# A change to a kernel

A Trainium2 kernel in raw Bass. Each change is traced through the code before it is run; then its result is given, and at the end why.

## The reference

~~~python
import numpy as np
import jax
import jax.numpy as jnp
def _softmax(x, axis=-1):
    return jax.nn.softmax(x, axis=axis)
def _gelu(x):
    return jax.nn.gelu(x, approximate=True)
def _silu(x):
    return jax.nn.silu(x)
def _sigmoid(x):
    return jax.nn.sigmoid(x)
def _layernorm(x, axis=-1, eps=1e-05):
    m = jnp.mean(x, axis=axis, keepdims=True)
    v = jnp.var(x, axis=axis, keepdims=True)
    return (x - m) / jnp.sqrt(v + eps)
def _scatter_add(tgt, idx, src, axis=0):
    return tgt.at[idx].add(src)
def _segment_sum(src, seg, n):
    return jax.ops.segment_sum(src, seg, n)
kernel_name = 'mk_gnn_resnorm_d1_gnn_r8_366a8a'
def setup_inputs(seed: int=0):
    np.random.seed(seed)
    _w = jnp.asarray
    def _rec_inputs():
        import jax
        import jax.numpy as jnp
        _gk = jax.random.key(seed)
        x = -0.0003713 + 1 * jax.random.normal(jax.random.fold_in(_gk, 1), (6250, 256), jnp.float32)
        src = jax.random.randint(jax.random.fold_in(_gk, 2), (200000,), 0, 6250, jnp.int32)
        dst = jnp.minimum((6250 * jax.random.uniform(jax.random.fold_in(_gk, 3), (200000,)) ** 2.0).astype(jnp.int32), 49999)
        _o = jnp.argsort(dst, stable=True)
        src = src[_o]
        dst = dst[_o]
        edge_attr_16 = -0.000153872 + 1.00011 * jax.random.normal(jax.random.fold_in(_gk, 11), (200000, 16), jnp.float32)
        edge_attr_4 = 0.0007022 + 0.999661 * jax.random.normal(jax.random.fold_in(_gk, 12), (200000, 4), jnp.float32)
        return (x, src, dst, edge_attr_16, edge_attr_4)
    x, src, dst, edge_attr_16, edge_attr_4 = _rec_inputs()
    def _L0_gnn_setup():
        import jax, jax.numpy as jnp
        import numpy as np
        N, E, C, R, HID = (6250, 62500, 64, 16, 64)
        key = jax.random.key(seed)
        ks = jax.random.split(key, 24)
        g = lambda k, shape, s=1.0: jax.random.normal(k, shape, dtype=jnp.float32) * s
        cs = C ** (-0.5)
        inp = {'h': g(ks[0], (N, 4 * C)), 'edge_index': jax.random.randint(ks[1], (2, E), 0, N), 'edge_sh': g(ks[2], (E, 4)), 'edge_rbf': g(ks[3], (E, R)), 'W_up0': g(ks[4], (C, C), cs), 'W_up1': g(ks[5], (C, C), cs), 'M1': g(ks[6], (R, HID), R ** (-0.5)), 'M2': g(ks[7], (HID, HID), HID ** (-0.5)), 'M3': g(ks[8], (HID, HID), HID ** (-0.5)), 'M4': g(ks[9], (HID, 4 * C), HID ** (-0.5)), 'W_lin0': g(ks[10], (C, C), cs), 'W_lin1': g(ks[11], (C, C), cs), 'Wsc0': g(ks[12], (C, C), cs), 'Wsc1': g(ks[13], (C, C), cs), 'Wc0': g(ks[14], (C, 5)), 'Wc1': g(ks[15], (C, 4)), 'WB0': g(ks[16], (C, C), cs), 'WB1': g(ks[17], (C, C), cs), 'gamma0': jnp.ones((C,), jnp.float32), 'beta0': jnp.zeros((C,), jnp.float32), 'gamma1': jnp.ones((C,), jnp.float32)}
        return inp
    _L0_gnn_all = _L0_gnn_setup()
    _L0_gnn_in = {k: v for k, v in _L0_gnn_all.items() if k in ('W_up0', 'W_up1', 'M1', 'M2', 'M3', 'M4', 'W_lin0', 'W_lin1', 'Wsc0', 'Wsc1', 'Wc0', 'Wc1', 'WB0', 'WB1', 'gamma0', 'beta0', 'gamma1')}
    del _L0_gnn_all
    return {'x': x, 'src': src, 'dst': dst, 'edge_attr_16': edge_attr_16, 'edge_attr_4': edge_attr_4, 'L0_gnn_W_up0': _L0_gnn_in['W_up0'], 'L0_gnn_W_up1': _L0_gnn_in['W_up1'], 'L0_gnn_M1': _L0_gnn_in['M1'], 'L0_gnn_M2': _L0_gnn_in['M2'], 'L0_gnn_M3': _L0_gnn_in['M3'], 'L0_gnn_M4': _L0_gnn_in['M4'], 'L0_gnn_W_lin0': _L0_gnn_in['W_lin0'], 'L0_gnn_W_lin1': _L0_gnn_in['W_lin1'], 'L0_gnn_Wsc0': _L0_gnn_in['Wsc0'], 'L0_gnn_Wsc1': _L0_gnn_in['Wsc1'], 'L0_gnn_Wc0': _L0_gnn_in['Wc0'], 'L0_gnn_Wc1': _L0_gnn_in['Wc1'], 'L0_gnn_WB0': _L0_gnn_in['WB0'], 'L0_gnn_WB1': _L0_gnn_in['WB1'], 'L0_gnn_gamma0': _L0_gnn_in['gamma0'], 'L0_gnn_beta0': _L0_gnn_in['beta0'], 'L0_gnn_gamma1': _L0_gnn_in['gamma1']}
def reference(x, src, dst, edge_attr_16, edge_attr_4, L0_gnn_W_up0, L0_gnn_W_up1, L0_gnn_M1, L0_gnn_M2, L0_gnn_M3, L0_gnn_M4, L0_gnn_W_lin0, L0_gnn_W_lin1, L0_gnn_Wsc0, L0_gnn_Wsc1, L0_gnn_Wc0, L0_gnn_Wc1, L0_gnn_WB0, L0_gnn_WB1, L0_gnn_gamma0, L0_gnn_beta0, L0_gnn_gamma1):
    import jax
    import jax.numpy as jnp
    def _L0_gnn_ref(h, edge_index, edge_sh, edge_rbf, W_up0, W_up1, M1, M2, M3, M4, W_lin0, W_lin1, Wsc0, Wsc1, Wc0, Wc1, WB0, WB1, gamma0, beta0, gamma1):
        import jax, jax.numpy as jnp
        import numpy as np
        N, E, C, R, HID = (6250, 62500, 64, 16, 64)
        n = h.shape[0]
        h0 = h[:, :C]
        h1 = h[:, C:].reshape(n, C, 3)
        up0 = h0 @ W_up0
        up1 = jnp.einsum('ncx,cd->ndx', h1, W_up1)
        r = jax.nn.silu(edge_rbf @ M1)
        r = jax.nn.silu(r @ M2)
        r = jax.nn.silu(r @ M3)
        tpw = (r @ M4).reshape(-1, 4, C)
        snd, rcv = (edge_index[0], edge_index[1])
        x0 = up0[snd]
        x1 = up1[snd]
        sh0 = edge_sh[:, 0]
        sh1 = edge_sh[:, 1:]
        inv3 = 1.0 / jnp.sqrt(jnp.float32(3.0))
        m0e = tpw[:, 0] * x0 * sh0[:, None] + tpw[:, 3] * jnp.einsum('ecx,ex->ec', x1, sh1) * inv3
        m1e = tpw[:, 1][:, :, None] * x0[:, :, None] * sh1[:, None, :] + tpw[:, 2][:, :, None] * x1 * sh0[:, None, None]
        msg0 = jax.ops.segment_sum(m0e, rcv, num_segments=n)
        msg1 = jax.ops.segment_sum(m1e, rcv, num_segments=n)
        A0 = msg0 @ W_lin0
        A1 = jnp.einsum('ncx,cd->ndx', msg1, W_lin1)
        sc0 = h0 @ Wsc0
        sc1 = jnp.einsum('ncx,cd->ndx', h1, Wsc1)
        vv = jnp.sum(A1 * A1, -1)
        B0 = Wc0[:, 0] * A0 + Wc0[:, 1] * A0 * A0 + Wc0[:, 2] * vv + Wc0[:, 3] * A0 ** 3 + Wc0[:, 4] * A0 * vv
        B1 = (Wc1[:, 0] + Wc1[:, 1] * A0 + Wc1[:, 2] * A0 * A0 + Wc1[:, 3] * vv)[..., None] * A1
        o0 = B0 @ WB0 + sc0
        o1 = jnp.einsum('ncx,cd->ndx', B1, WB1) + sc1
        eps = jnp.float32(1e-05)
        mu = jnp.mean(o0, 0)
        xc = o0 - mu
        var = jnp.mean(xc * xc, 0)
        n0 = xc * jax.lax.rsqrt(var + eps) * gamma0 + beta0
        nrm1 = jnp.mean(jnp.sum(o1 * o1, -1) / 3.0, 0)
        n1 = o1 * (jax.lax.rsqrt(nrm1 + eps) * gamma1)[None, :, None]
        return jnp.concatenate([n0, n1.reshape(n, 3 * C)], -1)
    edge_index = jnp.stack([src, dst])
    x = _layernorm(x + _L0_gnn_ref(x, edge_index, edge_attr_4, edge_attr_16, L0_gnn_W_up0, L0_gnn_W_up1, L0_gnn_M1, L0_gnn_M2, L0_gnn_M3, L0_gnn_M4, L0_gnn_W_lin0, L0_gnn_W_lin1, L0_gnn_Wsc0, L0_gnn_Wsc1, L0_gnn_Wc0, L0_gnn_Wc1, L0_gnn_WB0, L0_gnn_WB1, L0_gnn_gamma0, L0_gnn_beta0, L0_gnn_gamma1), axis=-1)
    return x
_drawn_inputs = setup_inputs
def setup_inputs(seed=0):
    import zlib
    import numpy as np
    out = dict(_drawn_inputs(seed))
    spreads = {'L0_gnn_gamma0': (1.0, 0.2), 'L0_gnn_beta0': (0.0, 0.1), 'L0_gnn_gamma1': (1.0, 0.2)}
    factors = {'L0_gnn_Wsc0': 8.0, 'L0_gnn_Wsc1': 8.0}
    for name, (base, spread) in spreads.items():
        noise = np.random.default_rng([zlib.crc32(name.encode()), seed]).standard_normal(out[name].shape)
        drawn = base * np.exp(spread * noise) if base else spread * noise
        out[name] = jnp.asarray(drawn.astype(out[name].dtype))
    for name, factor in factors.items():
        out[name] = (out[name] * factor).astype(out[name].dtype)
    return out
~~~

## The kernel

This version passes the check below. Parts that the changes do not touch are left out, as marked.

~~~python
from contextlib import ExitStack
import concourse.bass as bass
from concourse import mybir
from concourse.alu_op_type import AluOpType as ALU
ACT = mybir.ActivationFunctionType
AX = mybir.AxisListType
F32 = mybir.dt.float32
I32 = mybir.dt.int32
BF16 = mybir.dt.bfloat16
P = 128
C = 64
J = 4
F = J * C
TG = 8
GE = TG * P
SLOTS = 4
BANKS = 4
STRIP = P // BANKS
NEAR = 24
REACH = 88
# ... lines 21 to 27 stand in the diff
class Shapes:
    def __init__(self, nodes, edges):
        self.nodes = nodes
        self.edges = edges
        self.tiles = -(-(nodes + REACH) // (2 * P))
        self.half = self.tiles * P
# ... lines 34 to 37 left out
        self.full_tiles = -(-edges // P)
        self.dump = self.rows
# ... lines 40 to 46 stand in the diff
def strip_of(bank):
    return STRIP * (first_tile(bank) // 2)
# ... lines 49 to 60 left out
def at_least(engine, semaphore, value):
    if isinstance(value, int) and value <= 0:
        return
    engine.wait_ge(semaphore, value)
def clear(engine, passed):
    engine.sem_inc(passed, 1)
# ... lines 67 to 81 stand in the diff
    looped(1, first, False)
    unrolled(first)
    looped(first + 1, final, True)
# ... lines 85 to 91 stand in the diff
    with engine.Fori(2, groups // SLOTS - 1) as i:
        for u in range(SLOTS):
# ... lines 94 to 96 left out
def in_pairs(engine, step, count, begin=0):
    last = count // 2 - 2
# ... lines 99 to 106 left out
def slot_of(i, u, ahead=0):
    return i + (u + ahead) // SLOTS, (u + ahead) % SLOTS
def build(nc, x_cm, edges_in, hand_in, dst_pt, dst_rows, first_dst, rbf_in, w_up_dram, table_dram, out, sz):
    G = sz.groups
    with ExitStack() as top:
        def sem(name):
            return top.enter_context(nc.semaphore(name))
        def keep(name, shape, dt=F32):
            return top.enter_context(nc.sbuf_tensor(name, shape, dt))
        up_dram = nc.dram_tensor("up_rows", (sz.rows, F), F32, kind="Internal").ap()
# ... lines 117 to 123 stand in the diff
        parts = {}
        for name, width in WEIGHT_PARTS:
            parts[name] = table[:, at:at + width]
            at += width
        w_m4 = parts["w_m4"]
        eps_col = keep("eps_col", [P, 1])
        lane_row = keep("lane_row", [P, P])
        lane_col = keep("lane_col", [P, 1])
        rel = keep("rel", [P, sz.edge_tiles], BF16)
        strip_at = keep("strip_at", [P, G])
        base_i = keep("base_i", [P, G], I32)
        misfit = keep("misfit", [1, 1], I32)
        edges = [keep(f"edges{s}", [P, 5 * TG]) for s in range(SLOTS)]
        idx = [edges[s][:, 0:TG].bitcast(I32) for s in range(SLOTS)]
        sh = [edges[s][:, TG:5 * TG].rearrange("p (t k) -> p t k", t=TG) for s in range(SLOTS)]
        rbf_slots = keep("rbf", [P, 4 * P])
        rbf = [rbf_slots[32 * s:32 * (s + 1), :] for s in range(SLOTS)]
        loaded = [sem(f"loaded{s}") for s in range(SLOTS)]
        table_in = sem("table_in")
        def load_edges(sp, g, u):
            sp.dma_start(edges[u][:, :], edges_in[bass.ds(g * P, P), :]).then_inc(loaded[u], 16)
            sp.dma_start(rbf[u], rbf_in[bass.ds(g * 32, 32), :]).then_inc(loaded[u], 16)
        with ExitStack() as ctx:
            def sb(name, shape, dt=F32):
                return ctx.enter_context(nc.sbuf_tensor(name, shape, dt))
            CH = 2
            chunks = [range(t, min(t + CH, sz.tiles)) for t in range(0, sz.tiles, CH)]
# ... lines 151 to 164 left out
            up_ps = [[ctx.enter_context(nc.psum_tensor(f"up_ps{s}_{q}", [P, J, 2, C], F32))
# ... lines 166 to 169 left out
            x_in = [sem(f"p1_x_in{k}") for k in range(len(chunks))]
# ... lines 171 to 177 left out
            block = ctx.enter_context(nc.Block())
            @block.sync
# ... lines 180 to 187 stand in the diff
                sp.dma_start(first_i[:, :, :].rearrange("p j g -> p (j g)"),
                             first_dst.to_broadcast([P, BANKS * G])).then_inc(dst_in, 16)
                sp.dma_start(table[:, :], table_dram).then_inc(table_in, 16)
                for k in range(2, len(chunks)):
# ... lines 192 to 194 left out
                for s in range(2):
                    sp.wait_ge(up_out[s], 16 * ((len(chunks) + 1 - s) // 2))
            @block.gpsimd
            def _(pool):
                nc.gpsimd.memset(identity[:, :], 0.0).then_inc(patterns, 1)
                nc.gpsimd.iota(lane_row_i[:, :], [[1, P]], base=0, channel_multiplier=0).then_inc(patterns, 1)
                nc.gpsimd.iota(lane_col_i[:, :], [[0, 1]], base=0, channel_multiplier=1).then_inc(patterns, 1)
                pool.wait_ge(patterns, 3)
                nc.gpsimd.affine_select(out=identity[:, :], in_=identity[:, :], compare_op=ALU.not_equal,
                                        fill=1.0, base=0, pattern=[[-1, P]],
                                        channel_multiplier=1).then_inc(patterns, 1)
                nc.gpsimd.memset(sums[:, :, :], 0.0).then_inc(patterns, 1)
                pool.wait_ge(patterns, 5)
            @block.scalar
            def _(act):
                def project(k):
                    s = k % 2
                    at_least(act, up_out[s], 16 * (k // 2))
                    for q, t in enumerate(chunks[k]):
                        act.wait_ge(up_done, t + 1)
                        nc.scalar.activation(up_sb[s][:, q, :, :, :].rearrange("p h j c -> p j h c"),
                                             up_ps[s][q][:, :, :, :], ACT.Copy).then_inc(copied, 1)
                    act.wait_ge(copied, chunks[k].stop)
                    act.dma_start(
                        up_dram[2 * P * chunks[k].start:2 * P * chunks[k].stop, :].rearrange("(q p) f -> p q f", p=P),
                        up_sb[s][:, 0:len(chunks[k]), :, :, :].rearrange("p q h j c -> p (q h) (j c)"),
                    ).then_inc(up_out[s], 16)
                for k in range(len(chunks)):
                    project(k)
            @block.vector
            def _(dve):
# ... lines 226 to 230 left out
                for h in range(2):
                    cols = slice(h * C, (h + 1) * C)
# ... lines 233 to 291 left out
            def _(pe):
                pe.wait_ge(w_up_in, 16)
                def project(k):
                    s = k % 2
                    pe.wait_ge(x_in[k], 16)
                    if k >= 2:
# ... lines 298 to 304 stand in the diff
                    project(k)
                pe.wait_ge(far_made, 1)
                nc.tensor.matmul(count_ps[:, :], ones[:, :], far[:, 0:1], start=True, stop=True).then_inc(counted, 1)
# ... lines 308 to 318 stand in the diff
    G = sz.groups
    def full(g):
        return min(TG, max(0, sz.full_tiles - g * TG)) if isinstance(g, int) else TG
    def tiles_of(g, b):
        return min(2, max(0, full(g) - first_tile(b)))
    w_m1, w_m2, w_m3, w_m4 = parts["w_m1"], parts["w_m2"], parts["w_m3"], parts["w_m4"]
    with ExitStack() as ctx:
        def sb(name, shape, dt=F32):
            return ctx.enter_context(nc.sbuf_tensor("near_" + name, shape, dt))
        def ps(name, shape):
            return ctx.enter_context(nc.psum_tensor("near_" + name, shape, F32))
        def sem(name):
            return ctx.enter_context(nc.semaphore("near_" + name))
# ... lines 332 to 339 left out
        shift = [sb(f"shift{s}", [P, REACH]) for s in range(2)]
# ... lines 341 to 352 left out
        gathered = [sem(f"gathered{s}") for s in range(SLOTS)]
# ... lines 354 to 361 left out
            sem(f"{name}_cleared") for name in ("gathers", "loads", "fetches"))
        hand_idx_in, by_hand = sem("hand_idx_in"), [sem(f"by_hand{s}") for s in range(2)]
# ... lines 364 to 370 stand in the diff
                g = SLOTS * i + u
                if not (isinstance(g, int) and g < SLOTS):
                    at_least(sp, prod_done, BANKS * (g - SLOTS + 1))
                    clear(sp, loads_cleared)
                    load_edges(sp, g, u)
# ... lines 376 to 385 stand in the diff
                    clear(sp, fetches_cleared)
                begin, end = bundle(q)
                _loads, rows = nc.values_load_multi_w_load_instructions(
                    hand_idx[0:1, begin:end], engines=(mybir.EngineType.SP,), min_val=0, max_val=sz.rows - 1,
                    skip_runtime_bounds_check_because="sources are rows of x, as for the gathers")
                for p, row in zip(range(begin, end), rows):
                    sp.dma_start(X[SLOTS - 1][p:p + 1, TG, :],
                                 up_dram[bass.ds(row, 1), :]).then_inc(by_hand[q % 2], 16)
            with path.fast(sp):
                run_steps(sp, step, sz, 0)
                sp.wait_ge(added, G)
        @block.gpsimd
        def _(pool):
            def step(i, u, k, m, r):
                g = SLOTS * i + u
                pool.wait_ge(loaded[u], 16 * n_in * (i + 1))
                at_least(pool, prod_done, BANKS * (g - SLOTS + 1))
                clear(pool, gathers_cleared)
                for t in range(full(g) - in_hand(u, m, r)):
                    pool.indirect_dma_start(
                        out=X[u][:, t, :], out_offset=None, in_=up_dram[:, :],
                        in_offset=bass.IndirectOffsetOnAxis(ap=idx[u][:, t:t + 1], axis=0),
                    ).then_inc(gathered[u], 16)
            with path.fast(pool):
                run_steps(pool, step, sz, 0)
        @block.tensor
        def _(pe):
# ... lines 413 to 469 left out
            def step(i, u, k, m, r):
# ... lines 471 to 473 left out
                ahead = not (static and g + 1 >= G)
                here = not (static and g >= G)
# ... lines 476 to 509 left out
        def _(act):
# ... lines 511 to 521 left out
            def step(i, u, k, m, r):
                g = SLOTS * i + u
                static = isinstance(g, int)
                ni, nu = slot_of(i, u, 1)
                if not (static and g + 1 >= G):
                    silu(0, ni, nu)
                    silu(1, ni, nu)
                    silu(2, ni, nu)
                if not (static and not 1 <= g <= G):
                    copy_strips(g - 1, (u - 1) % 2)
                if k is not None and u == 0:
                    node.take(act, k, 0, tile_ps, k)
                if k is not None and u == SLOTS - 1:
                    node.give(act, k, 0, tile_ps)
# ... lines 536 to 545 left out
        def _(dve):
            def make_hot(g, i, u):
# ... lines 548 to 554 left out
                nc.vector.tensor_tensor(hot[u % 2][:, :, :, :],
                                        marks.unsqueeze(2).to_broadcast([P, TG, 4, NEAR]),
                                        sh[u][:, :, :].unsqueeze(3).to_broadcast([P, TG, 4, NEAR]),
                                        ALU.mult).then_inc(hot_done, 1)
            def make_shift(g, u):
                at_least(dve, shifted, g - 1)
                nc.vector.tensor_tensor(shift[u % 2][:, :], lanes,
                                        strip_at[:, bass.ds(g, 1)].to_broadcast([P, REACH]),
                                        ALU.is_equal).then_inc(shift_done, 1)
            def products(g, i, u, m, r, b):
                n = tiles_of(g, b)
                if n == 0:
# ... lines 567 to 574 stand in the diff
                    for s in range(2):
                        dve.wait_ge(by_hand[s], 16 * hand_rows[s] * (m + 1))
                dve.wait_ge(mm4, BANKS * g + b + 1)
                nc.vector.tensor_tensor(prod[u % 2][:, t, 0::7, :], tpw_ps[b][:, 0:n, 0::3, :],
                                        X[u][:, from_t, 0:C].unsqueeze(2).to_broadcast([P, n, 2, C]), ALU.mult)
# ... lines 580 to 585 left out
            def add_nodes(g):
                first = dve.value_load(base_i[0:1, bass.ds(g, 1)], min_val=0, max_val=sz.rows - REACH)
                here = sums[:, :, bass.ds(first, REACH)]
# ... lines 589 to 591 left out
            def step(i, u, k, m, r):
                g = SLOTS * i + u
                static = isinstance(g, int)
                here = not (static and g >= G)
# ... lines 596 to 622 left out
def edges_any(nc, block, path, sz, up_dram, sums_dram, dst_pt, dst_rows, load_edges, idx, sh, rbf, loaded, parts,
              lane_col, base_i, sums):
    G = sz.groups
# ... lines 626 to 629 left out
    with ExitStack() as ctx:
        def sb(name, shape, dt=F32):
            return ctx.enter_context(nc.sbuf_tensor("any_" + name, shape, dt))
        def ps(name, shape):
            return ctx.enter_context(nc.psum_tensor("any_" + name, shape, F32))
        def sem(name):
            return ctx.enter_context(nc.semaphore("any_" + name))
# ... lines 637 to 643 left out
        scaled = [sb(f"scaled{s}", [P, TG, 2, C]) for s in range(2)]
# ... lines 645 to 652 left out
        before = sb("before", [P, TG, P], BF16)
# ... lines 654 to 668 left out
        gathered = [sem(f"gathered{s}") for s in range(SLOTS)]
# ... lines 670 to 688 left out
        def _(sp):
            def step(i, u):
                g = SLOTS * i + u
                at_least(sp, msg_done, g - SLOTS + 1)
                if not (isinstance(g, int) and g < SLOTS):
                    load_edges(sp, g, u)
                at_least(sp, rank_step, 4 * (g - 2) + 1)
                sp.dma_start(drow_i[:, u % 2, :],
                             dst_rows[bass.ds(g, 1), :].to_broadcast([P, GE])).then_inc(drow_in[u % 2], 16)
            with path.general(sp):
                sp.dma_start(dst_i, dst_pt).then_inc(dst_in, 16)
                sp.wait_ge(zeros_made, 1)
                per = sz.sum_rows // P
                sp.dma_start(sums_dram.rearrange("(p r) f -> p r f", p=P),
                             zeros[:, :].unsqueeze(1).to_broadcast([P, per, F])).then_inc(zeroed, 16)
# ... lines 704 to 711 stand in the diff
                if not (static and g >= G):
                    pool.wait_ge(loaded[u], 16 * n_in * (i + 1))
                    at_least(pool, msg_done, g - SLOTS + 1)
                    clear(pool, gathers_cleared)
                    for t in range(TG):
# ... lines 717 to 719 left out
                        ).then_inc(gathered[u], 16)
# ... lines 721 to 744 left out
        def _(pe):
# ... lines 746 to 774 left out
            def step(i, u):
# ... lines 776 to 778 left out
                ahead = not (static and g + 1 >= G)
                here = not (static and g >= G)
# ... lines 781 to 800 left out
        def _(act):
            def silu(layer, i, u):
# ... lines 803 to 805 left out
                bank = hid_ps[(u + layer % 2) % 2]
# ... lines 807 to 839 left out
            def step(i, u):
# ... lines 841 to 843 left out
                ahead = not (static and g + 1 >= G)
                here = not (static and g >= G)
# ... lines 846 to 881 left out
        def _(dve):
            def make_hot(g, i, u):
                dve.wait_ge(drow_in[u % 2], 16 * (2 * i + u // 2 + 1))
                at_least(dve, summed, TG * (g - 1))
                here = rel[:, bass.ds(g * TG, TG)].unsqueeze(2).to_broadcast([P, TG, P])
# ... lines 887 to 928 left out
            def step(i, u):
# ... lines 930 to 933 left out
                ahead = not (static and g + 1 >= G)
# ... lines 935 to 965 left out
            with path.general(dve):
                nc.vector.memset(zeros[:, :], 0.0).then_inc(zeros_made, 1)
                dve.wait_ge(dst_in, 16)
                nc.vector.tensor_tensor(rel[:, :].rearrange("p (g t) -> p g t", t=TG),
                                        dst_i.rearrange("p (g t) -> p g t", t=TG),
                                        base_i[:, :].unsqueeze(2).to_broadcast([P, G, TG]),
                                        ALU.subtract).then_inc(rel_done, 1)
                nc.vector.tensor_copy(base_f[:, :], base_i[:, :]).then_inc(rel_done, 1)
                dve.wait_ge(rel_done, 2)
                dve.wait_ge(lower_made, 2)
# ... lines 976 to 981 stand in the diff
        def sem(name):
            return ctx.enter_context(nc.semaphore("collect_" + name))
        def ps(name, shape):
            return ctx.enter_context(nc.psum_tensor("collect_" + name, shape, F32))
        rows = [ctx.enter_context(nc.sbuf_tensor(f"collect_rows{s}", [P, F], F32)) for s in range(2)]
# ... lines 987 to 992 left out
        def _(sp):
            def load(i, s):
                n = 2 * i + s
                at_least(sp, turned, n - 1)
                sp.dma_start(rows[s][:, :], sums_dram[bass.ds(n * P, P), :]).then_inc(rows_in[s], 16)
            with path.general(sp):
                in_pairs(sp, load, tiles)
                sp.wait_ge(node.o_squared, sz.tiles)
        @block.tensor
        def _(pe):
            def turn(i, s):
                n = 2 * i + s
                pe.wait_ge(rows_in[s], 16 * (i + 1))
                at_least(pe, kept, n - 1)
                for b in range(2):
                    done = nc.tensor.transpose(turn_ps[s][:, b, :], rows[s][:, b * P:(b + 1) * P], identity[:, :])
                done.then_inc(turned, 1)
            with path.general(pe):
                in_pairs(pe, turn, tiles)
                pe.wait_ge(kept, tiles)
                for k in range(sz.tiles):
                    at_least(pe, node.o_squared, k)
                    node.linear(pe, k, 0, tile_ps)
                    node.back(pe, k, 0, tile_ps)
        @block.scalar
        def _(act):
            def keep(i, s):
                n = 2 * i + s
                act.wait_ge(turned, n + 1)
                nc.scalar.activation(sums[:, :, bass.ds(n * P, P)], turn_ps[s][:, :, :], ACT.Copy).then_inc(kept, 1)
            with path.general(act):
                in_pairs(act, keep, tiles)
                for k in range(sz.tiles):
                    node.take(act, k, 0, tile_ps, k)
                    node.give(act, k, 0, tile_ps)
        @block.vector
        def _(dve):
            with path.general(dve):
                for k in range(sz.tiles):
                    for part in range(9):
                        node.contract(dve, k, 0, acc[:, :], part)
                for k in range(sz.tiles):
                    node.add_up(dve, k)
class NodeWork:
    def __init__(self, nc, ctx, sz, x, sums, parts):
        def sb(name, shape):
            return ctx.enter_context(nc.sbuf_tensor("node_" + name, shape, F32))
        def sem(name):
            return ctx.enter_context(nc.semaphore("node_" + name))
        self.nc, self.sums = nc, sums
        self.x = x
        self.w_lin = parts["w_lin"].rearrange("p (v c) -> p v c", v=3)
        self.w_self, self.w_back = (parts[name].rearrange("p (v c) -> p v c", v=2) for name in ("w_self", "w_back"))
# ... lines 1046 to 1073 left out
    def contract(self, dve, k, s, acc, part):
        nc, step = self.nc, self.poly_step
# ... lines 1076 to 1103 left out
        if part == 6:
            dve.wait_ge(step, 7 * k + 6)
            nc.vector.scalar_tensor_tensor(out=acc, in0=vv, scalar=self.poly0[:, 4:5], in1=acc, op0=ALU.mult,
                                           op1=ALU.add).then_inc(step, 1)
        if part == 7:
            dve.wait_ge(step, 7 * k + 7)
            nc.vector.scalar_tensor_tensor(out=acc, in0=acc, scalar=self.poly0[:, 0:1], in1=a0, op0=ALU.add,
                                           op1=ALU.mult).then_inc(self.acc_done, 1)
        if part == 8:
            dve.wait_ge(self.acc_done, k + 1)
# ... lines 1114 to 1124 stand in the diff
        nc = self.nc
        act.wait_ge(self.o_done, k + 1)
        nc.scalar.activation(self.outputs(k), bank[:, :, :].rearrange("p (b e) n -> p b (e n)", b=2),
                             ACT.Copy).then_inc(self.o_out, 1)
        nc.scalar.activation(self.a_sq[s][:, :, :], bank[:, 1:4, :], ACT.Square,
                             accum_out=self.o1_squares[:, bass.ds(k, 1)]).then_inc(self.o_squared, 1)
    def add_up(self, dve, k):
        dve.wait_ge(self.o_out, k + 1)
        self.nc.vector.tensor_reduce(self.o0_sums[:, bass.ds(k, 1)], self.sums[:, 0, bass.ds(k * (2 * P), P)], AX.X,
                                     ALU.add).then_inc(self.o_summed, 1)
def finish(nc, block, sz, x, sums, out, identity, fold_halves, parts, eps_col, node):
    Q = 2
    batches = [range(t, min(t + Q, sz.tiles)) for t in range(0, sz.tiles, Q)]
# ... lines 1138 to 1140 left out
    with ExitStack() as ctx:
        def sb(name, shape, dt=F32):
            return ctx.enter_context(nc.sbuf_tensor("fin_" + name, shape, dt))
        def ps(name, shape):
            return ctx.enter_context(nc.psum_tensor("fin_" + name, shape, F32))
        def sem(name):
            return ctx.enter_context(nc.semaphore("fin_" + name))
# ... lines 1148 to 1151 left out
        mean = sb("mean", [P, 2])
        power = sb("power", [P, 2])
# ... lines 1154 to 1160 stand in the diff
        rs = [sb(f"rs{s}", [P, Q, 2]) for s in range(2)]
        nb = [sb(f"nb{s}", [P, Q, 2]) for s in range(2)]
        y = [sb(f"y{s}", [P, Q, 2, F]) for s in range(2)]
        z_ps = [[ps(f"z_ps{s}_{q}", [P, J, P]) for q in range(Q)] for s in range(2)]
# ... lines 1165 to 1167 left out
        gain_step = sem("gain_step")
        z_done, z_turned = sem("z_done"), sem("z_turned")
        bn_step, mv_done, sd_done = sem("bn_step"), sem("mv_done"), sem("sd_done")
# ... lines 1171 to 1181 stand in the diff
                s = m % 2
                sp.wait_ge(y_done, tiles.stop)
                sp.dma_start(out[2 * P * tiles.start:2 * P * tiles.stop, :].rearrange("(a p) f -> p a f", p=P),
                             y[s][:, 0:len(tiles), :, :].rearrange("p q h f -> p (q h) f")).then_inc(y_out[s], 16)
            for s in range(2):
                sp.wait_ge(y_out[s], 16 * ((len(batches) + 1 - s) // 2))
        @block.tensor
        def _(pe):
# ... lines 1190 to 1194 left out
            pe.wait_ge(mean_done, 1)
            nc.tensor.matmul(stat_ps[:, 1:4], fold_halves[:, :], total[:, 1:4], start=True,
# ... lines 1197 to 1207 stand in the diff
        def _(act):
            nc.scalar.activation(unused[:, :], eps_col[:, 0:1], ACT.Sqrt)
            act.wait_ge(mean_done, 1)
            nc.scalar.activation(squares[:, 0:whole * P].rearrange("p (t n) -> p t n", n=P), o[:, 0, 0:whole, 0, :],
                                 ACT.Square, bias=mean[:, 1:2], accum_out=total[:, 1:2]).then_inc(squares_done, 1)
# ... lines 1213 to 1221 left out
            nc.scalar.activation(root[:, :], power[:, :], ACT.Sqrt, bias=eps_col[:, 0:1]).then_inc(root_done, 1)
            for m, tiles in enumerate(batches):
                s, used = m % 2, len(tiles)
                act.wait_ge(mv_done, 2 * tiles.stop)
                nc.scalar.activation(sd[s][:, 0:used, :], mv[s][:, 0:used, :, 1], ACT.Sqrt,
                                     bias=eps_col[:, 0:1]).then_inc(sd_done, 1)
                act.wait_ge(nb_done, m + 1)
# ... lines 1229 to 1238 stand in the diff
            dve.wait_ge(node.o_summed, sz.tiles)
            dve.wait_ge(node.o_squared, sz.tiles)
            nc.vector.tensor_reduce(total[:, 0:1], node.o0_sums[:, :], AX.X, ALU.add).then_inc(total0, 1)
            nc.vector.tensor_reduce(total[:, 3:4], node.o1_squares[:, :], AX.X, ALU.add)
# ... lines 1243 to 1245 left out
            nc.vector.tensor_scalar(mean[:, 1:2], stat_ps[:, 0:1], -1.0 / nodes, None, ALU.mult).then_inc(mean_done, 1)
# ... lines 1247 to 1250 left out
            nc.vector.tensor_scalar(power[:, 0:1], power[:, 0:1], 1.0 / nodes, None, ALU.mult).then_inc(power_done, 1)
            dve.wait_ge(root_done, 1)
            nc.vector.reciprocal(gain[:, 0:2], root[:, :]).then_inc(gain_step, 1)
            dve.wait_ge(gain_step, 1)
            nc.vector.tensor_tensor(gain[:, 2:3], gain[:, 0:1], affine[:, 0:1], ALU.mult)
            nc.vector.tensor_tensor(gain[:, 3:4], gain[:, 1:2], affine[:, 2:3], ALU.mult).then_inc(gain_step, 1)
            dve.wait_ge(gain_step, 2)
            nc.vector.tensor_tensor(shift[:, 0:1], mean[:, 1:2], gain[:, 2:3], ALU.mult).then_inc(gain_step, 1)
# ... lines 1259 to 1283 stand in the diff
                for q, t in enumerate(tiles):
                    dve.wait_ge(z_turned, t + 1)
                    for h in range(2):
                        nc.vector.bn_stats(bn[s][:, q, h, :],
                                           z_ps[s][q][:, :, h * C:(h + 1) * C]).then_inc(bn_step, 1)
# ... lines 1289 to 1293 left out
            def scales(m):
                tiles, s = batches[m], m % 2
                used = len(tiles)
                dve.wait_ge(sd_done, m + 1)
                at_least(dve, y_done, tiles.start - Q)
                nc.vector.reciprocal(rs[s][:, 0:used, :], sd[s][:, 0:used, :]).then_inc(rs_done, 1)
                dve.wait_ge(rs_done, m + 1)
# ... lines 1301 to 1316 stand in the diff
        both = np.zeros((2 * m.shape[0], 2 * m.shape[1]), m.dtype)
        both[:m.shape[0], :m.shape[1]] = m
# ... lines 1319 to 1329 left out
    parts = {
        "w_lin": w_lin, "w_self": scalar_vector("Wsc"), "w_back": scalar_vector("WB"),
        "w_m1": np.tile(two_blocks(w["M1"]), (SLOTS, 1)),
        "w_m2": two_blocks(w["M2"]), "w_m3": two_blocks(w["M3"]), "w_m4": two_blocks(m4),
        "poly0": np.tile(w["Wc0"], (2, 1)), "poly1": np.tile(w["Wc1"], (2, 1)), "affine": np.tile(affine, (2, 1)),
    }
    return scalar_vector("W_up"), np.concatenate([parts[name] for name, _width in WEIGHT_PARTS], axis=1)
def kernel(x, src, dst, edge_attr_16, edge_attr_4, **layer):
# ... lines 1338 to 1340 left out
    x, src, dst, rbf, sh = (np.asarray(v) for v in (x, src, dst, edge_attr_16, edge_attr_4))
    sz = Shapes(x.shape[0], src.shape[0])
# ... lines 1343 to 1349 stand in the diff
    rbf_p = np.pad(rbf, ((0, more), (0, 0))).reshape(sz.groups, 2, 4 * P, 16)
    arrays = {
        "x_cm": x_cm,
        "edges_in": np.concatenate([
            np.ascontiguousarray(src_p.transpose(0, 2, 1), np.int32).view(np.float32).reshape(sz.groups * P, TG),
            sh_p.transpose(0, 2, 1, 3).reshape(sz.groups * P, TG * 4)], axis=1),
        "hand_in": src_p[2 * SLOTS - 1::2 * SLOTS, TG - 1, :],
        "dst_pt": dst_p.transpose(2, 0, 1).reshape(P, sz.edge_tiles),
        "dst_rows": dst_p.reshape(sz.groups, GE),
        "first_dst": dst_p[:, 0::TG // BANKS, 0].T.reshape(1, BANKS * sz.groups),
        "rbf_in": rbf_p.transpose(0, 1, 3, 2).reshape(sz.groups * 32, 4 * P),
    }
    arrays["w_up"], arrays["table"] = lay_out_weights(
        {name.removeprefix("L0_gnn_"): np.asarray(v) for name, v in layer.items()})
# ... lines 1364 to 1366 left out
           for name, a in arrays.items()}
    out = nc.dram_tensor("out_dram", (sz.rows, F), F32, kind="ExternalOutput").ap()
# ... lines 1369 to 1372 stand in the diff
~~~

## The check

Each version is built for the chip and then run in the instruction-level simulator with its race detector on. The run must end, and the outputs must be finite and agree with the reference within bounds. A version can fail by a data race, a semaphore race, a deadlock, NaN or inf, wrong values, a read of memory that it has not written, or a refusal by the build. The simulator fills memory that was never written with NaN and refuses most reads of bytes that still belong to an earlier tile.

## Change 1, to the kernel above

~~~diff
--- before.py
+++ after.py
@@ -21,7 +21,8 @@
 OWN_DOTS = 2
 EPS = 1e-5
 LATE = 2
-BUNDLES = 7
+TURN = 3
+BUNDLES = SLOTS * TURN - 2
 WEIGHT_PARTS = (("w_lin", 9 * C), ("w_self", 2 * P), ("w_back", 2 * P), ("w_m1", P), ("w_m2", P), ("w_m3", P),
                 ("w_m4", 2 * F), ("poly0", 5), ("poly1", 4), ("affine", 3))
 WEIGHT_COLUMNS = sum(width for _name, width in WEIGHT_PARTS)
@@ -40,7 +41,7 @@
         self.sum_rows = self.rows + P
         self.rounds = self.groups // SLOTS
         self.early = self.tiles - LATE
-        self.hand_tiles = self.rounds // 2
+        self.hand_tiles = self.rounds // TURN
         self.node_from = self.rounds - self.early
 def first_tile(bank):
     return 4 * (bank % 2) + 2 * (bank // 2)
@@ -67,15 +68,15 @@
 def bundle(q):
     return q * P // BUNDLES, (q + 1) * P // BUNDLES
 def run_steps(engine, step, sz, extra):
-    first, final = sz.node_from // 2, (sz.rounds - 1) // 2
+    first, final = sz.node_from // TURN, (sz.rounds - 1) // TURN
     def unrolled(m):
-        for i in range(2 * m, min(2 * m + 2, sz.rounds)):
+        for i in range(TURN * m, min(TURN * m + TURN, sz.rounds)):
             for u in range(SLOTS):
-                step(i, u, i - sz.node_from if i >= sz.node_from else None, m, i % 2)
+                step(i, u, i - sz.node_from if i >= sz.node_from else None, m, i % TURN)
     def looped(begin, end, nodes):
         with engine.Fori(begin, end) as m:
-            for r in range(2):
-                i = 2 * m + r
+            for r in range(TURN):
+                i = TURN * m + r
                 for u in range(SLOTS):
                     step(i, u, i - sz.node_from if nodes else None, m, r)
     unrolled(0)
@@ -85,7 +86,7 @@
     unrolled(final)
     for g in range(sz.groups, sz.groups + extra):
         i = g // SLOTS
-        step(i, g % SLOTS, None, i // 2, i % 2)
+        step(i, g % SLOTS, None, i // TURN, i % TURN)
 def run_groups(engine, step, groups, extra):
     for g in range(2 * SLOTS):
         step(g // SLOTS, g % SLOTS)
@@ -117,7 +118,7 @@
         sums_dram = nc.dram_tensor("message_sums", (sz.sum_rows, F), F32, kind="Internal").ap()
         identity = keep("identity", [P, P])
         fold_halves = keep("fold_halves", [P, P])
-        x = keep("x", [P, J, sz.half])
+        x = keep("x", [P, sz.tiles, J, P])
         sums = keep("sums", [P, 2, sz.rows])
         table = keep("table", [P, WEIGHT_COLUMNS])
         at = 0
@@ -180,8 +181,9 @@
             def _(sp):
                 sp.dma_start(w_up[:, :, :].rearrange("p v c -> p (v c)"), w_up_dram).then_inc(w_up_in, 16)
                 def load(k):
-                    at = slice(chunks[k].start * P, chunks[k].stop * P)
-                    sp.dma_start(x[:, :, at], x_cm[:, :, at]).then_inc(x_in[k], 16)
+                    at = slice(chunks[k].start, chunks[k].stop)
+                    sp.dma_start(x[:, at, :, :].rearrange("p t j n -> p (t j n)"),
+                                 x_cm[:, at.start * F * 2:at.stop * F * 2]).then_inc(x_in[k], 16)
                 load(0)
                 load(1)
                 sp.dma_start(dst_i[:, :], dst_pt).then_inc(dst_in, 16)
@@ -298,7 +300,7 @@
                         pe.wait_ge(copied, chunks[k - 2].stop)
                     for q, t in enumerate(chunks[k]):
                         for j in range(J):
-                            last = nc.tensor.matmul(up_ps[s][q][:, j, :, :], x[:, j, t * P:(t + 1) * P],
+                            last = nc.tensor.matmul(up_ps[s][q][:, j, :, :], x[:, t, j, :],
                                                     w_up[:, min(j, 1), :], start=True, stop=True)
                         last.then_inc(up_done, 1)
                 for k in range(len(chunks)):
@@ -308,11 +310,12 @@
         with nc.Block() as block:
             path = Path(misfit)
             node = NodeWork(nc, top, sz, x, sums, parts)
+            any_pool = edges_any(nc, block, path, sz, up_dram, sums_dram, dst_pt, dst_rows, load_edges, idx, sh, rbf,
+                                 loaded, parts, lane_col, base_i, sums)
+            collect(nc, block, path, sz, sums_dram, identity, sums, node)
             edges_near(nc, block, path, sz, up_dram, hand_in, load_edges, idx, sh, rbf, loaded, parts, lane_row, rel, strip_at,
                        base_i, sums, node)
-            edges_any(nc, block, path, sz, up_dram, sums_dram, dst_pt, dst_rows, load_edges, idx, sh, rbf, loaded,
-                      parts, lane_col, base_i, sums)
-            collect(nc, block, path, sz, sums_dram, identity, sums, node)
+            block.gpsimd(any_pool)
             finish(nc, block, sz, x, sums, out, identity, fold_halves, parts, eps_col, node)
 def edges_near(nc, block, path, sz, up_dram, hand_in, load_edges, idx, sh, rbf, loaded, parts, lane_row, rel, strip_at, base_i,
                sums, node):
@@ -364,7 +367,7 @@
         n_in = 2
         hand_rows = [sum(bundle(q)[1] - bundle(q)[0] for q in range(s, BUNDLES, 2)) for s in range(2)]
         def in_hand(u, m, r):
-            return r == 1 and u == SLOTS - 1 and not (isinstance(m, int) and m >= sz.hand_tiles)
+            return r == TURN - 1 and u == SLOTS - 1 and not (isinstance(m, int) and m >= sz.hand_tiles)
         @block.sync
         def _(sp):
             def step(i, u, k, m, r):
@@ -376,10 +379,10 @@
                 phase = SLOTS * r + u
                 if phase == 2 and not (isinstance(m, int) and m >= sz.hand_tiles):
                     sp.dma_start(hand_idx[:, :], hand_in[bass.ds(m, 1), :]).then_inc(hand_idx_in, 16)
-                if phase >= 3 and not (isinstance(m, int) and m >= sz.hand_tiles):
-                    fetch_rows(m, phase - 3)
-                if phase < 2 and not (isinstance(m, int) and m < 1):
-                    fetch_rows(m - 1, phase + 5)
+                if phase >= SLOTS - 1 and not (isinstance(m, int) and m >= sz.hand_tiles):
+                    fetch_rows(m, phase - SLOTS + 1)
+                if phase == 0 and not (isinstance(m, int) and m < 1):
+                    fetch_rows(m - 1, BUNDLES - 1)
             def fetch_rows(n, q):
                 if q == 0:
                     sp.wait_ge(hand_idx_in, 16 * (n + 1))
@@ -567,8 +570,8 @@
                     return
                 t = from_t = slice(first_tile(b), first_tile(b) + n)
                 if b == 0:
-                    pair = 2 * TG - 1 if u == SLOTS - 1 else 2 * TG
-                    dve.wait_ge(gathered[u], 16 * (pair * m + TG * r + full(g) - in_hand(u, m, r)))
+                    turn = TG * TURN - (u == SLOTS - 1)
+                    dve.wait_ge(gathered[u], 16 * (turn * m + TG * r + full(g) - in_hand(u, m, r)))
                     at_least(dve, summed, g - 1)
                 if b == BANKS - 1 and in_hand(u, m, r):
                     from_t = slice(TG - 2, TG + 1, 2)
@@ -704,8 +707,7 @@
                 sp.wait_ge(rel_done, 1)
                 run_groups(sp, step, G, 0)
                 sp.wait_ge(scattered, 16 * G * TG)
-        @block.gpsimd
-        def _(pool):
+        def pool_body(pool):
             def step(i, u):
                 g = SLOTS * i + u
                 static = isinstance(g, int)
@@ -976,6 +978,7 @@
                 sum_first(0, 0)
                 sum_last(0, 0)
                 run_groups(dve, step, G, 0)
+        return pool_body
 def collect(nc, block, path, sz, sums_dram, identity, sums, node):
     tiles = sz.rows // P
     with ExitStack() as ctx:
@@ -1114,11 +1117,11 @@
             nc.vector.scalar_tensor_tensor(out=self.b[s][:, 0, :], in0=vv, scalar=self.poly0[:, 2:3], in1=acc,
                                            op0=ALU.mult, op1=ALU.add).then_inc(self.b_done, 1)
     def back(self, pe, k, s, bank):
-        nc, here, b = self.nc, self.x[:, :, bass.ds(k * P, P)], self.b[s]
+        nc, here, b = self.nc, self.x[:, bass.ds(k, 1), :, :], self.b[s]
         pe.wait_ge(self.b_done, 2 * k + 2)
-        nc.tensor.matmul(bank[:, 0, :], self.w_self[:, 0, :], here[:, 0, :], start=True, stop=False)
+        nc.tensor.matmul(bank[:, 0, :], self.w_self[:, 0, :], here[:, 0, 0, :], start=True, stop=False)
         nc.tensor.matmul(bank[:, 0, :], self.w_back[:, 0, :], b[:, 0, :], start=False, stop=True)
-        nc.tensor.matmul(bank[:, 1:4, :], self.w_self[:, 1, :], here[:, 1:4, :], start=True, stop=False)
+        nc.tensor.matmul(bank[:, 1:4, :], self.w_self[:, 1, :], here[:, 0, 1:4, :], start=True, stop=False)
         nc.tensor.matmul(bank[:, 1:4, :], self.w_back[:, 1, :], b[:, 1:4, :], start=False,
                          stop=True).then_inc(self.o_done, 1)
     def give(self, act, k, s, bank):
@@ -1154,7 +1157,7 @@
         root = sb("root", [P, 2])
         gain = sb("gain", [P, 4])
         shift = sb("shift", [P, 2])
-        z = [sb(f"z{s}", [P, J, Q * P]) for s in range(2)]
+        z = [sb(f"z{s}", [P, Q, J, P]) for s in range(2)]
         bn = [sb(f"bn{s}", [P, Q, 2, 6]) for s in range(2)]
         mv = [sb(f"mv{s}", [P, Q, 2, 2]) for s in range(2)]
         sd = [sb(f"sd{s}", [P, Q, 2]) for s in range(2)]
@@ -1171,11 +1174,8 @@
         rs_done, nb_done = sem("rs_done"), sem("nb_done")
         moments_cleared = sem("moments_cleared")
         y_done = sem("y_done")
+        scaled, scalars_done = sem("scaled"), sem("scalars_done")
         y_out = [sem(f"y_out{s}") for s in range(2)]
-        def features(row, bank, h):
-            cols = slice(h * C, (h + 1) * C)
-            return ((row[:, 0:C], bank[:, 0, cols]),
-                    (row[:, C:F].rearrange("p (c k) -> p k c", k=3), bank[:, 1:4, cols]))
         @block.sync
         def _(sp):
             for m, tiles in enumerate(batches):
@@ -1197,11 +1197,12 @@
                              stop=True).then_inc(folded, 1)
             for m, tiles in enumerate(batches):
                 s = m % 2
-                pe.wait_ge(z_done, 2 * (m + 1) + tiles.stop)
+                pe.wait_ge(scalars_done, m + 1)
+                pe.wait_ge(z_done, 2 * (m + 1))
                 for q, t in enumerate(tiles):
                     at_least(pe, y_done, t - 2 * Q + 1)
                     for j in range(J):
-                        last = nc.tensor.transpose(z_ps[s][q][:, j, :], z[s][:, j, q * P:(q + 1) * P],
+                        last = nc.tensor.transpose(z_ps[s][q][:, j, :], z[s][:, q, j, :],
                                                    identity[:, :])
                     last.then_inc(z_turned, 1)
         @block.scalar
@@ -1229,10 +1230,21 @@
                 at_least(act, y_out[s], 16 * (m // 2))
                 for q in range(used):
                     for h in range(2):
-                        for to, frm in features(y[s][:, q, h, :], z_ps[s][q], h):
-                            last = nc.scalar.activation(to, frm, ACT.Identity, bias=nb[s][:, q, h:h + 1],
-                                                        scale=rs[s][:, q, h:h + 1])
+                        last = nc.scalar.activation(y[s][:, q, h, :].rearrange("p (j c) -> p j c", j=J),
+                                                    z_ps[s][q][:, :, h * C:(h + 1) * C], ACT.Identity,
+                                                    bias=nb[s][:, q, h:h + 1], scale=rs[s][:, q, h:h + 1])
                     last.then_inc(y_done, 1)
+        @block.gpsimd
+        def _(pool):
+            pool.wait_ge(gain_step, 4)
+            for m, tiles in enumerate(batches):
+                s, of = m % 2, slice(tiles.start, tiles.stop)
+                to = z[s][:, 0:len(tiles), 0, :]
+                at_least(pool, z_turned, tiles.start - Q)
+                nc.gpsimd.tensor_scalar(to, o[:, 0, of, 0, :], gain[:, 2:3], shift[:, 1:2], ALU.mult,
+                                        ALU.add).then_inc(scaled, 1)
+                pool.wait_ge(scaled, m + 1)
+                nc.gpsimd.tensor_tensor(to, to, x[:, of, 0, :], ALU.add).then_inc(scalars_done, 1)
         @block.vector
         def _(dve):
             nodes = float(sz.nodes)
@@ -1259,25 +1271,18 @@
             dve.wait_ge(gain_step, 3)
             nc.vector.tensor_tensor(shift[:, 1:2], shift[:, 0:1], affine[:, 1:2], ALU.add).then_inc(gain_step, 1)
             dve.wait_ge(gain_step, 4)
-            nc.vector.tensor_scalar(x[:, 0, :], x[:, 0, :], shift[:, 1:2], None, ALU.add).then_inc(gain_step, 1)
-            dve.wait_ge(gain_step, 5)
-            def residual(m, vectors):
+            def residual(m):
                 tiles, s = batches[m], m % 2
                 at_least(dve, z_turned, tiles.start - Q)
-                at = slice(tiles.start * P, tiles.stop * P)
                 of = slice(tiles.start, tiles.stop)
-                to = z[s][:, :, 0:len(tiles) * P].rearrange("p j (t n) -> p j t n", n=P)
-                more = x[:, :, at].rearrange("p j (t n) -> p j t n", n=P)
-                if not vectors:
-                    nc.vector.scalar_tensor_tensor(out=to[:, 0, :, :], in0=o[:, 0, of, 0, :], scalar=gain[:, 2:3],
-                                                   in1=more[:, 0, :, :], op0=ALU.mult, op1=ALU.add).then_inc(z_done, 1)
-                    return
-                nc.vector.scalar_tensor_tensor(out=to[:, 1, :, :], in0=o[:, 0, of, 1, :], scalar=gain[:, 3:4],
-                                               in1=more[:, 1, :, :], op0=ALU.mult, op1=ALU.add).then_inc(z_done, 1)
-                for q, t in enumerate(tiles):
-                    nc.vector.scalar_tensor_tensor(out=to[:, 2:4, q, :], in0=o[:, 1, t, :, :], scalar=gain[:, 3:4],
-                                                   in1=more[:, 2:4, q, :], op0=ALU.mult,
-                                                   op1=ALU.add).then_inc(z_done, 1)
+                used = len(tiles)
+                nc.vector.scalar_tensor_tensor(out=z[s][:, 0:used, 1, :], in0=o[:, 0, of, 1, :], scalar=gain[:, 3:4],
+                                               in1=x[:, of, 1, :], op0=ALU.mult, op1=ALU.add).then_inc(z_done, 1)
+                nc.vector.scalar_tensor_tensor(
+                    out=z[s][:, 0:used, 2:4, :].rearrange("p t j n -> p t (j n)"),
+                    in0=o[:, 1, of, :, :].rearrange("p t e n -> p t (e n)"), scalar=gain[:, 3:4],
+                    in1=x[:, of, 2:4, :].rearrange("p t j n -> p t (j n)"), op0=ALU.mult,
+                    op1=ALU.add).then_inc(z_done, 1)
             def moments(m):
                 tiles, s = batches[m], m % 2
                 at_least(dve, sd_done, m - 1)
@@ -1301,16 +1306,13 @@
                 nc.vector.scalar_tensor_tensor(out=nb[s][:, 0:used, :], in0=mv[s][:, 0:used, :, 0], scalar=-1.0,
                                                in1=rs[s][:, 0:used, :], op0=ALU.mult, op1=ALU.mult).then_inc(nb_done, 1)
             for m in range(2):
-                residual(m, False)
-                residual(m, True)
+                residual(m)
             for m in range(len(batches)):
                 ahead = m + 2 < len(batches)
                 moments(m)
-                if ahead:
-                    residual(m + 2, False)
                 scales(m)
                 if ahead:
-                    residual(m + 2, True)
+                    residual(m + 2)
 def lay_out_weights(w):
     import numpy as np
     def two_blocks(m):
@@ -1343,7 +1345,7 @@
     more = sz.padded_edges - sz.edges
     xp = np.pad(x, ((0, sz.rows - sz.nodes), (0, 0)))
     comps = np.concatenate([xp[:, None, :C], xp[:, C:].reshape(sz.rows, C, 3).transpose(0, 2, 1)], axis=1)
-    x_cm = comps.reshape(sz.tiles, 2, P, J, C).transpose(1, 4, 3, 0, 2).reshape(P, J, sz.half)
+    x_cm = comps.reshape(sz.tiles, 2, P, J, C).transpose(1, 4, 0, 3, 2).reshape(P, sz.tiles * J * P)
     src_p = np.pad(src, (0, more), mode="edge").reshape(sz.groups, TG, P)
     dst_p = np.pad(dst, (0, more), mode="edge").reshape(sz.groups, TG, P)
     sh_p = np.pad(sh, ((0, more), (0, 0))).reshape(sz.groups, TG, P, 4)
@@ -1369,4 +1371,5 @@
     build(nc, aps["x_cm"], aps["edges_in"], aps["hand_in"], aps["dst_pt"], aps["dst_rows"], aps["first_dst"],
           aps["rbf_in"], aps["w_up"], aps["table"], out, sz)
     result = run(nc, [{name + "_dram": a for name, a in arrays.items()}], core_ids=[0])
-    return result.results[0]["out_dram"][:sz.nodes]
+    y = result.results[0]["out_dram"][:sz.nodes].reshape(sz.nodes, J, C)
+    return np.concatenate([y[:, 0], y[:, 1:].transpose(0, 2, 1).reshape(sz.nodes, 3 * C)], axis=1)
~~~

### Trace

1. The hunks in order.
   - Constants: `TURN = 3`, `BUNDLES = 10` (was 7).
   - `hand_tiles = rounds // TURN`.
   - `run_steps`: rounds taken three at a time.
   - `x` becomes [P, tiles, J, P], with its load and the projection's operand.
   - `edges_any` and `collect` built before `edges_near`; the Pool body of `edges_any` registered afterwards.
   - `in_hand`, the `fetch_rows` phases and the `gathered` wait.
   - `back` reads the new `x`.
   - `z` becomes [P, Q, J, P]; new semaphores `scaled` and `scalars_done`; `features` removed; PE waits changed.
   - One activation per half into `y`.
   - A GpSimd body for component 0; `residual` reduced to two DVE instructions.
   - Host: `x_cm` layout and the permutation of the result.

2. Sizes. `tiles` = ceil((6250+88)/256) = 25. `full_tiles` = ceil(200000/128) = 1563. The definition of `groups` is left out; with TG = 8 and a multiple of SLOTS it comes to 196, so `rounds` = 49, `early` = 23, `node_from` = 26 and `hand_tiles` = 16 (24 before). The finding in step 4 does not need the exact group count.

3. Does `run_steps` cover each round once?
   - `first` = 8, `final` = 16.
   - `unrolled(0)` gives i = 0..2, `looped(1, 8)` gives 3..23, `unrolled(8)` gives 24..26 (k = 0 at 26), and `looped(9, 16)` gives 27..47 (k = 1..21).
   - `unrolled(16)` gives only i = 48 with k = 22, through `min(TURN * m + TURN, sz.rounds)`.
   - An extra step at g = 196 has m = 16, r = 1. In the loops g stays at or below 191, where all eight tiles are full, so `full(g)` = TG is right.
   - The coverage is exact.

4. Which group is the hand-fetched one, and which sources does it get? `in_hand` now holds for `r == TURN - 1 and u == SLOTS - 1`, so i = 3m+2 and g = 4(3m+2)+3 = 12m+11: groups 11, 23, 35, ..., 191.
   - SP reads `hand_in[bass.ds(m, 1), :]`, row m.
   - The host line is `"hand_in": src_p[2 * SLOTS - 1::2 * SLOTS, TG - 1, :]`. It is printed and no hunk touches it. Row m is tile 7 of group 8m+7: groups 7, 15, 23, ...
   - At m = 0 the rows placed in `X[3][:, TG, :]` are the sources of group 7, while the products that use them are for group 11.
   - At m = 1 they come from group 15 for group 23; at m = 15, from group 127 for group 191.
   - 8m+7 = 12m+11 has no solution for m ≥ 0, so all 16 hand tiles carry wrong sources.
   - No bound is met: the array has 24 rows and m ends at 15, and every value is still a valid node row. Nothing stops the run; the data are finite and wrong.

5. Are those rows really consumed? For bank 3, `first_tile(3)` = 6 and `from_t = slice(TG - 2, TG + 1, 2)` selects tiles 6 and 8, so tile 7's source features come from X[..][8]. Pool issues `full(g) - in_hand(...)` = 7 gathers and never fetches tile 7. The wrong rows enter the messages while `sh`, `rbf` and `dst` are those of group 11.

6. Is the effect large enough?
   - 16 × 128 = 2048 edges get another edge's source.
   - Group 11's tile 7 covers edges 12160..12287. With `dst` near 6250·(e/200000)², this is about node 23, which has some 264 edges, so about half its sum is replaced.
   - Further on, around node 3000, a node has about 23 edges, so 128 consecutive sorted edges cover about five whole nodes.
   - The sums go through a cubic polynomial in A0 and then a layernorm over each row. Some tens of rows are wrong at the size of their message term, far beyond rounding.

7. The hand fetch's ordering.
   - Phases 3..11 issue q = 0..8, and phase 0 of the next turn issues q = 9. For m = 15 that falls at i = 48, u = 0.
   - Bundle limits are 0, 12, 25, 38, 51, 64, 76, 89, 102, 115, 128. Even bundles hold 64 rows and odd ones 64, and DVE waits for `16 * hand_rows[s] * (m + 1)` = 1024(m+1).
   - Could q = 0 overwrite rows still read? At g = 12m+3 SP waits `prod_done` ≥ 4·12m, so group 12m-1, the last reader, is done.
   - Could q = 9 deadlock? Its SP step g = 12m+12 needs only groups up to 12m+8, below the consumer 12m+11.
   - `hand_idx` is reloaded at phase 2, after q = 9's register loads at phase 0. The fetches are ordered.

8. The `gathered` counts. Slot 3 gains 8+8+7 = 23 per turn, and `turn` = 24-1 = 23. At r = 2 the wait is 23m+16+8-1, matching. At g = 195 (m = 16, r = 0) it is 368+3. Other slots use 24 per turn. These agree.

9. The `x` layout. `x_cm` transposed as (1, 4, 0, 3, 2) gives (h c), t, j, n, with 512 columns per tile. The load takes `at.start * F * 2` = 512·start, so both sides match. `x[:, t, j, :]` is [128,128]. `here[:, 0, 1:4, :]` has 384 columns, within one PSUM bank.

10. Build order. The fast and general bodies are alternatives under `Path`, whose text is left out. The Pool body is registered after that of `edges_near`, and nothing printed shows an effect on the fast path.

11. The new Pool body.
   - It waits `gain_step` ≥ 4, which follows `gain[:, 2:3]` (2) and `shift[:, 1:2]` (4). DVE had already waited for `o_summed` and `o_squared`.
   - All operands are in SBUF, as GpSimd requires.
   - `scaled` ≥ m+1 separates its two instructions, which the Trainium skill's page "GPSIMD Engine Reference" asks for only across cores.
   - For m = 2, `z_turned` ≥ 2 frees `z[0]`.
   - DVE writes components 1 and 2:4, disjoint from Pool's 0. PE waits `scalars_done` ≥ m+1 and `z_done` ≥ 2(m+1), and `residual` increments twice.
   - No race is found.

12. Output. `y` is written as (j, c), and the host splits J and C and transposes back to (c, k). The old `gain_step` value 5 and its wait went together. The last batch has one tile, and its slices use `len(tiles)`.

13. Weighing. Synchronisation, bounds and shapes hold where printed. The one fault is certain on every schedule: `hand_in` keeps its stride of 8 groups while its consumer moved to a stride of 12. The run is expected to end with finite values that differ from the reference.

Verdict before the run: it gives wrong values (chance of passing: 4 in 100).

### Result

The version gave wrong values.

~~~text
output 0 (6250, 256): relative error 3.519e-02 (under 2e-2 is asked for); farthest at (210, 0): 3.582754611968994 for -2.053439140319824
~~~

## Trying a fix

Step 4 found this fault: `hand_in` still takes every eighth group from 7, while `in_hand` consumes groups 12m+11. The relative error 3.519e-02 and the farthest element (210, 0), 3.58 for -2.05, fit sums built from another group's sources. The host stride must follow `TURN`.

~~~diff
--- before.py
+++ after.py
@@ -1356,5 +1356,5 @@
             np.ascontiguousarray(src_p.transpose(0, 2, 1), np.int32).view(np.float32).reshape(sz.groups * P, TG),
             sh_p.transpose(0, 2, 1, 3).reshape(sz.groups * P, TG * 4)], axis=1),
-        "hand_in": src_p[2 * SLOTS - 1::2 * SLOTS, TG - 1, :],
+        "hand_in": src_p[TURN * SLOTS - 1::TURN * SLOTS, TG - 1, :],
         "dst_pt": dst_p.transpose(2, 0, 1).reshape(P, sz.edge_tiles),
         "dst_rows": dst_p.reshape(sz.groups, GE),
~~~

Row m of `hand_in` becomes tile 7 of group 12m+11, the group whose products read `X[3][:, TG, :]`. With 196 groups the slice yields 16 rows, and m ends at 15, so the last read is still in bounds. The shape of `hand_in` follows from the array. Steps 7 and 8 found the counts consistent; the remaining risk is a second value error in a left-out line, hidden by this one. Chance of passing: 93 in 100.

The patched version passed the check.

The patched version passed, which confirms the wrong source rows as the fault and leaves no second value error that the check sees; it was not run on a chip. The patch cures the fault: it changes which sources fill `hand_in`, adds no wait, and gives up no part of the change. The forecast's "With 196 groups" rests on left-out lines, as step 2 says of its own count.

## Why change 1 failed

The rule comes from the code alone: row m of `hand_in` must be built from the group whose products consume it at trip m, so the host stride and the turn of `run_steps` are one number. Before the change the turn was two rounds, which matched the literal 2 in the host line. Since the fault lies in the host data, a chip would compute the same wrong sums (not run).

The trace in hindsight. The forecast before the first run was right, by the real cause. Step 4 decided it, step 5 showed that the rows are consumed, and step 6 that the error is large. Step 10 rests on `Path`, whose text is left out. The patched version changes only the `hand_in` line and passes, so for the simulator the build order, the bundles, the `gathered` counts, the new Pool body and the output layout work together; no run tested any of them alone.

To carry over. When a loop's period changes, search the host-side packing for the old period, written as a literal or not, and compare the group that each row is built from with the group that consumes it at the first and last trip.
